# A change to a kernel

A Trainium2 kernel in raw Bass. Each change is traced through the code before it is run; then its result is given, and at the end why.

## The inputs

From the reference program:

~~~python
kernel_name = 'mk_cond_resid_d2_seqx_r8_1a7272'
~~~

The reference program's inputs, by name, type and shape:

~~~text
x: float32 [32, 32, 256]
cond_2048: float32 [32, 256]
L1_cond_ada_w: float32 [256, 1536]
L1_cond_ada_b: float32 [1536]
L1_cond_qkv_w: float32 [256, 6144]
L1_cond_qkv_b: float32 [6144]
L1_cond_out_w: float32 [2048, 256]
L1_cond_out_b: float32 [256]
L1_cond_ffn_w1: float32 [256, 1024]
L1_cond_ffn_b1: float32 [1024]
L1_cond_ffn_w2: float32 [1024, 256]
L1_cond_ffn_b2: float32 [256]
~~~

## The kernel

This version passes the check below. Parts that the changes do not touch are left out, as marked.

~~~python
from contextlib import ExitStack
import concourse.bass as bass
from concourse import mybir
F32 = mybir.dt.float32
F32R = mybir.dt.float32r
ALU = mybir.AluOpType
ACT = mybir.ActivationFunctionType
AX_X = mybir.AxisListType.X
P = 128
HALVES = 2
EPS = 1e-6
def cond_resid_block_kernel(nc, x, cond, ada_w, ada_b, qkv_w, qkv_b, out_w, out_b,
                            ffn_w1, ffn_b1, ffn_w2, ffn_b2, out):
    B, T, C = x.shape
    TOK = B * T
    CT = C // P
    INNER = out_w.shape[0]
    NH = INNER // P
    GH = 4
    NG = NH // GH
    NU = HALVES * NG
    HT = TOK // HALVES
    TG = HT // P
    QB = P // T
    MLP = ffn_w1.shape[1]
    MT = MLP // P
    ADA = ada_w.shape[1] // P
    SCALE = float(P) ** -0.5
    PIECE = 512
    UB = 2 * GH + TG
    assert B == T and 2 * CT * B == P
    assert T == 32 and HT == PIECE and GH * P == PIECE and CT == 2 and MT == 8 and NG == 4
    B_QKV, B_ADA = 0, 3 * NH
    B_V = 2 * NH
    B_OUT = B_ADA + ADA
    B_F1 = B_OUT + CT
    B_F2 = B_F1 + MT
    NBIAS = B_F2 + CT
    SHIFT1, SCALE1, GATE1, SHIFT2, SCALE2, GATE2 = range(6)
    ADA1 = 2 * CT
    CHUNKS = [(0, HT // 2), (HT // 2, HT // 2), (HT, HT)]
    NC = len(CHUNKS)
    NORMS = CHUNKS + [(0, HT), (HT, HT)]
    PE_LAGS = [[13] + [lag for pair in zip(range(31, 22, -1), range(14, 23)) for lag in pair], list(range(14, 17))]
    DVE_LAGS = [[j for j in range(T) if j not in lags] for lags in PE_LAGS]
    DIAG_LAGS = PE_LAGS[0]
    ND = len(DIAG_LAGS) * CT
    BY_ACT = [(d, ct) for d in range(len(DIAG_LAGS)) for ct in range(CT) if ct == 0 or d % 2]
    BY_POOL = [(d, 1) for d in range(0, len(DIAG_LAGS), 2)]
    STEPS_BEFORE = [0, CT * len(DVE_LAGS[0])]
    with ExitStack() as ctx:
        def sb(name, shape, dt=F32):
            return ctx.enter_context(nc.sbuf_tensor(name, shape, dt))
        def sem(name):
            return ctx.enter_context(nc.semaphore(name))
        x0 = sb("x0", [P, CT, TOK])
        xc = sb("xc", [P, CT, TOK])
        x1h = sb("x1h", [P, CT, TOK], F32R)
# ... lines 59 to 64 left out
        with nc.sbuf_tensor("xtok", [P, 2 * TG, C], F32) as xtok:
# ... lines 66 to 68 left out
        pt = sb("pt", [P, GH, TG, P])
        oh = sb("oh", [P, GH, HT], F32R)
        ol = sb("ol", [P, GH, HT], F32R)
        sd = sb("sd", [P, PIECE])
        pe_ = sb("pexp", [P, PIECE])
        pn = sb("pnorm", [P, PIECE])
        ident = sb("ident", [P, P])
        ones = sb("ones", [P, P])
        ones_r = sb("ones_r", [P, P], F32R)
# ... lines 78 to 85 left out
        rc = sb("rc", [P, GH * TG])
        ve = sb("ve", [P, TG])
        rs = sb("rs", [P, TG])
        rsh = sb("rsh", [P, TG], F32R)
        rsl = sb("rsl", [P, TG], F32R)
        mhalf = sb("mhalf", [P, TG])
        vt = sb("vt", [P, TG, T])
        with nc.sbuf_tensor("diag", [P, ND, P], F32) as diag, \
                nc.sbuf_tensor("adaw", [P, CT, ada_w.shape[1]], F32) as adaw:
            pass
        hh = sb("hh", [P, MT, HT], F32R)
        hl = sb("hl", [P, MT, HT], F32R)
        q_sb = pool[:, 0:2048].rearrange("p (h t) -> p h t", h=GH)
        k_sb = pool[:, 2048:4096].rearrange("p (h t) -> p h t", h=GH)
        v_sb = pool[:, 4096:6144].rearrange("p (g n) -> p g n", g=TG)
        late_raw = yacc[:, :, 0:PIECE]
        hf = q_sb
        sq2 = k_sb
        otok = v_sb
        banks = [ctx.enter_context(nc.psum_tensor(f"bank{i}", [P, 512], F32)) for i in range(8)]
        PB, S_BANK, OB, YB = banks[0:3], banks[3], banks[4:6], banks[6:8]
        s_x = [sem(f"x_chunk{n}_loaded") for n in range(NC)]
        s_row = [sem("cond_loaded"), sem("biases_loaded")]
        s_adaw = [sem("adaw_first_loaded"), sem("adaw_rest_loaded")]
        s_raw = [sem(f"raw_{n}_loaded") for n in ("q", "k", "v", "o")]
        s_const, s_id0, s_zero = sem("constants_set"), sem("ident_zeroed"), sem("pt_zeroed")
        s_condt, s_cond = sem("cond_transposed"), sem("cond_copied")
        s_bt, s_btc = sem("biases_transposed"), sem("biases_copied")
        s_xt = sem("x_transposed")
        s_xe = [sem("x_copied_v"), sem("x_copied_a"), sem("x_half1_copied")]
        s_diag = [sem("diagonals_by_scalar"), sem("diagonals_by_gpsimd")]
        s_cpe, s_cdve = sem("conv_pe_done"), sem("conv_dve_steps")
        s_cfirst = sem("conv_first_lag_first_quarter")
        s_adap, s_adac, s_adax = sem("ada_product"), sem("ada_rows_copied"), sem("ada_transposed")
        s_adat = sem("ada_steps")
        s_ones_r, s_mhi, s_mlo = sem("ones_rounded"), sem("mean_input_high"), sem("mean_input_low")
        s_in, s_mean, s_xm, s_sq = sem("ln_input"), sem("ln_mean"), sem("ln_centred"), sem("ln_squares")
        s_var, s_ve, s_rs, s_rb = sem("ln_var"), sem("ln_var_eps"), sem("ln_rstd"), sem("ln_rstd_spread")
        s_vt = sem("ln_var_transposed")
        s_rh, s_rl, s_rd = sem("ln_rstd_high"), sem("ln_rstd_low"), sem("ln_rstd_on_diagonal")
        s_sc, s_mod, s_x1f = sem("ln_scaled"), sem("ln_normed"), sem("x1_full")
        s_hi, s_lo = sem("x1_high"), sem("x1_low")
        s_whi = [sem(f"{n}_weights_high") for n in ("q", "k", "v", "o")]
        s_wlo = [sem(f"{n}_weights_low") for n in ("q", "k", "v", "o")]
        s_proj, s_ev = sem("projections"), sem("projections_copied")
        s_s, s_mx, s_sd, s_e = sem("scores"), sem("score_max"), sem("scores_less_max"), sem("exps")
        s_sum, s_rc, s_pn, s_pt = sem("exp_sums"), sem("sum_recips"), sem("probs"), sem("probs_transposed")
        s_pv, s_ohi, s_olo = sem("attn_out"), sem("attn_out_high"), sem("attn_out_low")
        s_y = sem("out_proj")
        s_res, s_xs, s_gt = sem("residual_gated"), sem("residuals_summed"), sem("ffn_gated")
        s_f1, s_hf, s_hhi = sem("ffn_hidden"), sem("gelu_done"), sem("hidden_high")
        s_hlo = (sem("hidden_low_even"), sem("hidden_low_odd"))
        s_f2, s_fin, s_ft = sem("ffn_out"), sem("result_ready"), sem("result_transposed")
        s_fe = (sem("result_copied_v"), sem("result_copied_a"))
        s_out = sem("stored")
        s_late, s_latehi, s_latelo = sem("late_raw_loaded"), sem("late_weights_high"), sem("late_weights_low")
        def part(t, ct, span):
            return t[:, ct, span[0]:span[0] + span[1]]
        def half(t, ct, n):
            return part(t, ct, (n * HT, HT))
        def by_batch(ap):
            return ap.rearrange("p (b t) -> p b t", t=T)
        def ada(chunk, ct, span):
            b0, nb = span[0] // T, span[1] // T
            return adaT[:, CT * chunk + ct, b0:b0 + nb].unsqueeze(2).to_broadcast([P, nb, T])
        def ln_in(n, ct):
            return part(xc if n < NC else yacc, ct, NORMS[n])
        def ln_c(n, ct):
            return part(yacc if n < NC else x0, ct, NORMS[n])
        def ln_sq(n, ct):
            if n < NC:
                return part(x0, ct, NORMS[n])
            return half(x0, ct, 1) if n == NC else sq2[:, ct, :]
        STAT_BANK = [S_BANK, S_BANK, S_BANK, S_BANK, OB[0]]
        CONV_BANK = [YB, OB]
        ADA_PARTS = [(0, ADA1), (ADA1, 2 * ADA1), (2 * ADA1, ADA)]
        ADA_ROWS = [PB[0][:, 0:P], S_BANK[:, 0:P], S_BANK[:, P:2 * P]]
        ADA_BANKS = [PB[0][:, P:2 * P], S_BANK[:, 2 * P:3 * P], S_BANK[:, 3 * P:4 * P]]
        ADA_STEPS = [1, 3, 4]
        ALL, FRONT, BACK = slice(0, HT), slice(0, HT // 2), slice(HT // 2, HT)
        FFN2_PIECES = [(0, 0, YB[0][:, ALL], ALL), (0, 1, YB[1][:, ALL], ALL), (1, 0, YB[0][:, ALL], ALL),
                       (1, 1, YB[1][:, FRONT], FRONT), (1, 1, PB[0][:, FRONT], BACK)]
        LAST_BANKS = [OB[0], PB[1]]
        x_v = x.rearrange("(n q) t c -> (q t) n c", q=QB)
        out_v = out.rearrange("(n q) t c -> (q t) n c", q=QB)
        qkv_v = qkv_w.rearrange("(k p) n -> p k n", p=P)
        block = ctx.enter_context(nc.Block())
        @block.sync
        def _(sp):
            def load_x(n):
                t0, nt = CHUNKS[n][0] // P, CHUNKS[n][1] // P
                sp.dma_start(xtok[:, t0:t0 + nt, :], x_v[:, t0:t0 + nt, :]).then_inc(s_x[n], 16)
            def load_adaw(i, c0, c1):
                sp.dma_start(adaw[:, :, c0:c1], ada_w.rearrange("(k p) n -> p k n", p=P)[:, :, c0:c1])\
                    .then_inc(s_adaw[i], 16)
            def load_qkv(U, i):
                if U:
                    sp.wait_ge(s_wlo[i], 2 * U)
                c0 = (U % NG) * PIECE + i * INNER
                sp.dma_start(raw[:, 1024 * i:1024 * (i + 1)].rearrange("p (k n) -> p k n", k=CT),
                             qkv_v[:, :, c0:c0 + PIECE]).then_inc(s_raw[i], 16)
            def load_out(U):
                if U:
                    sp.wait_ge(s_wlo[3], 2 * U)
                r0 = (U % NG) * PIECE
                sp.dma_start(raw[:, 3072:4096].rearrange("p (h n) -> p h n", h=GH),
                             out_w[r0:r0 + PIECE, :].rearrange("(h p) n -> p h n", p=P)).then_inc(s_raw[3], 16)
            load_x(0)
            load_x(1)
            load_adaw(0, 0, ADA1 * P)
            load_x(2)
            for at, src in ((B_QKV, qkv_b), (B_ADA, ada_b), (B_OUT, out_b), (B_F1, ffn_b1), (B_F2, ffn_b2)):
                n = src.shape[0] // P
                sp.dma_start(rows[at:at + n, :], src.rearrange("(n p) -> n p", p=P)).then_inc(s_row[1], 16)
            for i in range(3):
                load_qkv(0, i)
            load_out(0)
            load_adaw(1, ADA1 * P, ADA * P)
            for U in range(1, NU):
                for i in range(3):
                    load_qkv(U, i)
                load_out(U)
            w1_v = ffn_w1.rearrange("(k p) n -> p k n", p=P)
            w2_v = ffn_w2.rearrange("(k p) n -> p k n", p=P)
            for i in range(3):
                if i == 2:
                    sp.wait_ge(s_xs, CT)
                    for c in range(CT):
                        sp.dma_start(late_raw[:, c, :].rearrange("p (k n) -> p k n", k=2),
                                     w2_v[:, 4 + 2 * c:6 + 2 * c, :]).then_inc(s_late, 16)
                sp.wait_ge(s_wlo[i], 2 * NU)
                dst = raw[:, 1024 * i:1024 * (i + 1)]
                if i < 2:
                    sp.dma_start(dst, w1_v[:, i, :]).then_inc(s_raw[i], 16)
                else:
                    sp.dma_start(dst.rearrange("p (k n) -> p k n", k=4), w2_v[:, 0:4, :]).then_inc(s_raw[i], 16)
            def store(n, c0, c1):
                sp.dma_start(out_v[:, 2 * n:2 * n + 2, c0:c1],
                             otok[:, n, :].rearrange("p (m c) -> p m c", c=C)[:, :, c0:c1]).then_inc(s_out, 16)
            sp.wait_ge(s_fe[0], 1)
            store(0, 0, C)
            sp.wait_ge(s_fe[1], 1)
            store(1, 0, C)
            sp.wait_ge(s_fe[1], 2)
            store(3, 0, P)
            sp.wait_ge(s_fe[1], 3)
            store(2, 0, C)
            sp.wait_ge(s_fe[0], 2)
            sp.wait_ge(s_fe[1], 4)
            store(3, P, C)
            sp.wait_ge(s_out, 16 * 5)
        @block.gpsimd
        def _(g):
            g.memset(ident[:, :], 0.0).then_inc(s_id0, 1)
            g.wait_ge(s_id0, 1)
            g.affine_select(out=ident[:, :], in_=ident[:, :], compare_op=ALU.not_equal, fill=1.0,
                            base=0, pattern=[[-1, P]], channel_multiplier=1).then_inc(s_const, 1)
            g.memset(ones[:, :], 1.0 / C).then_inc(s_const, 1)
            g.memset(mhalf[:, :], -0.5).then_inc(s_const, 1)
            g.wait_ge(s_const, 3)
            g.wait_ge(s_cond, 1)
            for d, ct in BY_POOL:
                j = DIAG_LAGS[d]
                g.tensor_scalar(diag[:, CT * d + ct, :], ident[:, :], condT[:, ct, T - 1 - j:T - j], 0.0,
                                ALU.mult, ALU.add).then_inc(s_diag[1], 1)
            def low_part(U, p):
                i, cols = p // 2, slice(PIECE * p, PIECE * (p + 1))
                g.wait_ge(s_whi[i], 2 * U + p % 2 + 1)
                g.tensor_tensor(wl[:, cols], raw[:, cols], wh[:, cols].bitcast(F32), ALU.subtract)\
                    .then_inc(s_wlo[i], 1)
            def low_parts(U, i):
                low_part(U, 2 * i)
                low_part(U, 2 * i + 1)
            def rstd(n):
                nt = NORMS[n][1] // P
                at = (slice(0, P), slice(0, nt)) if n == 0 else (slice(0, T * nt), slice(0, TG))
                g.wait_ge(s_ve, n + 1)
                g.tensor_tensor(rs[at], ve[at], mhalf[at], ALU.pow).then_inc(s_rs, 1)
                if n in (2, 3):
                    g.wait_ge(s_rd, 2 * (n - 1))
# ... lines 266 to 278 left out
            for U in range(1, NU):
# ... lines 280 to 291 left out
                low_parts(U + 1, 2)
            def hidden_low(n, m):
                g.wait_ge(s_hhi, MT * n + m + 1)
                g.tensor_tensor(hl[:, m, :], hf[:, m % 4, :], hh[:, m, :].bitcast(F32), ALU.subtract)\
                    .then_inc(s_hlo[0], 1)
            for m in (0, 2):
                hidden_low(0, m)
            g.wait_ge(s_mlo, CT * 3)
            for m in (4, 6):
                hidden_low(0, m)
            rstd(4)
            for m in (0, 2, 4, 6):
                hidden_low(1, m)
        @block.scalar
        def _(a):
            a.dma_start(crow[:, :], cond).then_inc(s_row[0], 16)
            def high_parts(U, i):
                a.wait_ge(s_raw[i], 16 * (U + 1))
                if U and i < 3:
                    a.wait_ge(s_proj, UB * (U - 1) + (4 * (i + 1) if U > 1 else 6 + 2 * (i + 1)))
                elif U:
                    a.wait_ge(s_y, CT * U)
                for p in (2 * i, 2 * i + 1):
                    cols = slice(PIECE * p, PIECE * (p + 1))
                    a.activation(wh[:, cols], raw[:, cols], ACT.Copy).then_inc(s_whi[i], 1)
            def diagonals(n0, n1):
                for d, ct in BY_ACT[n0:n1]:
                    j = DIAG_LAGS[d]
                    a.activation(diag[:, CT * d + ct, :], ident[:, :], ACT.Copy,
                                 scale=condT[:, ct, T - 1 - j:T - j]).then_inc(s_diag[0], 1)
            a.wait_ge(s_const, 3)
            a.activation(rs[:, :], mhalf[:, :], ACT.Copy)
            a.wait_ge(s_cond, 1)
            diagonals(0, 2)
            for n in range(2):
                a.wait_ge(s_xt, n + 1)
                a.activation(part(x0, 1, CHUNKS[n]), (OB, YB)[n][1][:, 0:256], ACT.Copy).then_inc(s_xe[1], 1)
            diagonals(2, 20)
            for ct in range(CT):
                a.wait_ge(s_xt, 3 + ct)
                a.activation(half(x0, ct, 1), OB[ct][:, :], ACT.Copy).then_inc(s_xe[2], 1)
            diagonals(20, len(BY_ACT))
            a.wait_ge(s_adap, 1)
            a.activation(ada_rows[:, 0:P], ADA_ROWS[0], ACT.Copy).then_inc(s_adac, 1)
            a.wait_ge(s_bt, 1)
            a.activation(bT[:, :], PB[2][:, 0:NBIAS], ACT.Copy).then_inc(s_btc, 1)
            for i in range(3):
                high_parts(0, i)
            def squares(n):
                for ct in range(CT):
                    a.wait_ge(s_xm, CT * n + ct + 1)
                    a.activation(ln_sq(n, ct), ln_c(n, ct), ACT.Square).then_inc(s_sq, 1)
            def mean_high(n, ct):
                a.wait_ge(s_in, CT * n + ct + 1)
                a.activation(part(x1h, ct, NORMS[n]), ln_in(n, ct), ACT.Copy).then_inc(s_mhi, 1)
            def x1_high(n):
                for ct in range(CT):
                    a.wait_ge(s_x1f, CT * n + ct + 1)
                    a.activation(part(x1h, ct, NORMS[n]), ln_c(n, ct), ACT.Copy).then_inc(s_hi, 1)
            def bias(U, w, h):
                row = B_QKV + NH * w + GH * (U % NG) + h
                return bT[:, row:row + 1]
            def evac(U, j):
                a.wait_ge(s_proj, UB * U + j + 1)
                src = PB[j % 3][:, :]
                if j < 2 * GH:
                    a.activation((q_sb if j < GH else k_sb)[:, j % GH, :], src, ACT.Identity,
                                 bias=bias(U, j // GH, j % GH)).then_inc(s_ev, 1)
                else:
                    a.activation(v_sb[:, j - 2 * GH, :], src, ACT.Copy).then_inc(s_ev, 1)
            def evac_chunk(j):
                chunk, i = divmod(j, 6)
# ... lines 364 to 372 left out
                else:
                    a.activation(v_sb[:, t0 // P + i - 4, :], PB[j % 3][:, :], ACT.Copy).then_inc(s_ev, 1)
            def exps(U):
                a.wait_ge(s_sd, U + 1)
                a.activation(pe_[:, :], sd[:, :], ACT.Exp, scale=SCALE).then_inc(s_e, 1)
            def o_high(U, h):
                a.wait_ge(s_pv, GH * U + h + 1)
                a.activation(oh[:, h, :], OB[h % 2][:, :], ACT.Identity, bias=bias(U, 2, h)).then_inc(s_ohi, 1)
            squares(0)
            x1_high(0)
# ... lines 383 to 387 left out
            x1_high(1)
            a.activation(ones_r[:, :], ones[:, :], ACT.Copy).then_inc(s_ones_r, 1)
            for j in range(3, UB):
                if j == UB - 1:
# ... lines 392 to 398 left out
            for U in range(1, NU):
                for j in range(4):
                    evac(U, j)
                if U == 1:
                    a.wait_ge(s_adap, 3)
                    a.wait_ge(s_adax, 1)
                    a.activation(ada_rows[:, :], S_BANK[:, 0:2 * P], ACT.Copy).then_inc(s_adac, 1)
                o_high(U - 1, 0)
                o_high(U - 1, 1)
# ... lines 408 to 415 left out
                if U == NU - 1:
                    a.wait_ge(s_late, 16 * CT)
                    for i in range(CT):
                        a.activation(late_hi[:, i, :], late_raw[:, i, :], ACT.Copy)\
                            .then_inc(s_latehi, 1)
                if U == 3:
# ... lines 422 to 435 left out
            def hidden(n, m):
                a.wait_ge(s_f1, MT * n + m + 1)
                if MT * n + m >= 4:
                    a.wait_ge(s_hlo[m % 2], (MT * n + m - 4) // 2 + 1)
                a.activation(hf[:, m % 4, :], PB[m % 3][:, :], ACT.Gelu,
                             bias=bT[:, B_F1 + m:B_F1 + m + 1]).then_inc(s_hf, 1)
                a.wait_ge(s_hf, MT * n + m + 1)
                a.activation(hh[:, m, :], hf[:, m % 4, :], ACT.Copy).then_inc(s_hhi, 1)
            hidden(0, 0)
            hidden(0, 1)
            o_high(NU - 1, 0)
            hidden(0, 2)
            o_high(NU - 1, 1)
            hidden(0, 3)
            o_high(NU - 1, 2)
            o_high(NU - 1, 3)
            hidden(0, 4)
            mean_high(4, 0)
            mean_high(4, 1)
            hidden(0, 5)
            hidden(0, 6)
            squares(4)
            hidden(0, 7)
            x1_high(4)
            for m in range(MT):
                hidden(1, m)
            a.wait_ge(s_ft, 2)
            a.activation(otok[:, 1, :], OB[1][:, :], ACT.Copy).then_inc(s_fe[1], 1)
            back = otok[:, 3, :].rearrange("p (m c) -> p m c", c=C)
            a.wait_ge(s_ft, 3)
            a.activation(back[:, :, 0:P], OB[1][:, 0:2 * P].rearrange("p (m c) -> p m c", c=P), ACT.Copy)\
                .then_inc(s_fe[1], 1)
            a.wait_ge(s_ft, 4)
            a.activation(otok[:, 2, :], S_BANK[:, :], ACT.Copy).then_inc(s_fe[1], 1)
            a.wait_ge(s_ft, 6)
            a.activation(back[:, 1, P:C], LAST_BANKS[1][:, 0:P], ACT.Copy).then_inc(s_fe[1], 1)
        @block.vector
        def _(v):
            v.wait_ge(s_condt, 1)
            v.tensor_copy(condT[:, :, :], S_BANK[:, 0:CT * B].rearrange("p (k b) -> p k b", k=CT))\
                .then_inc(s_cond, 1)
            def first_lag(n):
                v.wait_ge(s_xe[0], n + 1)
                xs = part(x0, 0, CHUNKS[n])
                v.scalar_tensor_tensor(out=part(xc, 0, CHUNKS[n]), in0=xs, scalar=condT[:, 0, T - 1:T], in1=xs,
                                       op0=ALU.mult, op1=ALU.add).then_inc((s_cfirst, s_cdve)[n], 1)
            for n in range(2):
                v.wait_ge(s_xt, n + 1)
                v.tensor_copy(part(x0, 0, CHUNKS[n]), (OB, YB)[n][0][:, 0:256]).then_inc(s_xe[0], 1)
                if n == 0:
                    v.wait_ge(s_cond, 1)
                    first_lag(0)
            def conv(n, i0, i1):
                for i in range(i0, i1):
                    j = DVE_LAGS[n][i]
                    for ct in range(CT):
                        if n == 0 and i == 0 and ct == 0:
                            first_lag(1)
                            continue
                        xs = by_batch(half(x0, ct, n))
                        acc = by_batch(half(xc, ct, n))
                        w = condT[:, ct, T - 1 - j:T - j]
                        if n == 0 and i == 1 and ct == 0:
# ... lines 499 to 501 left out
                        m = v.scalar_tensor_tensor(out=acc[:, :, j:], in0=xs[:, :, :T - j], scalar=w,
                                                   in1=(acc if i else xs)[:, :, j:], op0=ALU.mult, op1=ALU.add)
                        if n == 1 and i == len(DVE_LAGS[1]) - 1:
                            m.then_inc(s_in, 1)
                        else:
                            m.then_inc(s_cdve, 1)
            def conv_sum(n):
                v.wait_ge(s_cdve, STEPS_BEFORE[1])
                j = PE_LAGS[0][0]
                for ct in range(CT):
                    v.wait_ge(s_cpe, ct + 1)
                    acc = by_batch(part(xc, ct, CHUNKS[n]))[:, :, j:]
                    v.tensor_tensor(acc, acc, by_batch(CONV_BANK[0][ct][:, :])[:, 8 * n:8 * n + 8, j:], ALU.add)\
                        .then_inc(s_in, 1)
            def conv_sum_half1():
                j = PE_LAGS[1][0]
                for ct in range(CT):
                    v.wait_ge(s_cpe, CT + ct + 1)
                    v.wait_ge(s_cdve, STEPS_BEFORE[1] + ct + 1)
                    acc = by_batch(half(xc, ct, 1))[:, :, j:]
                    v.tensor_tensor(acc, acc, by_batch(CONV_BANK[1][ct][:, :])[:, :, j:], ALU.add)\
                        .then_inc(s_cdve, 1)
            def centre(n):
                v.wait_ge(s_mean, n + 1)
                v.wait_ge(s_in, CT * (n + 1))
                for ct in range(CT):
                    v.tensor_tensor(ln_c(n, ct), ln_in(n, ct), STAT_BANK[n][:, 0:NORMS[n][1]], ALU.subtract)\
                        .then_inc(s_xm, 1)
            def scale_up(n):
                for ct in range(CT):
                    v.wait_ge(s_sq, CT * n + ct + 1)
                    c = by_batch(ln_c(n, ct))
                    v.tensor_tensor(c, c, ada(SCALE1 if n < NC else SCALE2, ct, NORMS[n]), ALU.mult)\
                        .then_inc(s_sc, 1)
            def var_eps(n):
                v.wait_ge(s_var, n + 1)
                strips = T * (NORMS[n][1] // P)
                if n == 0:
                    nt = NORMS[n][1] // P
                    v.tensor_scalar(ve[:, 0:nt], STAT_BANK[n][:, 0:nt], EPS, None, ALU.add).then_inc(s_ve, 1)
                else:
                    v.transpose(vt[0:strips], STAT_BANK[n][0:strips, 0:P].rearrange("p (k r) -> p k r", r=T))\
                        .then_inc(s_vt, 1)
                    v.wait_ge(s_vt, n)
                    v.tensor_scalar(ve[0:strips, :], vt[0:strips, :, 0:1].rearrange("p k r -> p (k r)"), EPS, None,
                                    ALU.add).then_inc(s_ve, 1)
            def rstd_diagonal(n):
# ... lines 549 to 551 left out
                v.scalar_tensor_tensor(out=rsl[:, :], in0=rs[:, :], scalar=float(C), in1=rsh[:, :].bitcast(F32),
                                       op0=ALU.mult, op1=ALU.subtract).then_inc(s_rl, 1)
                eye = ident[:, :].rearrange("p (t r) -> p t r", r=T).unsqueeze(2).to_broadcast([P, TG, TG, T])
                for t, r in ((x1h, rsh), (x1l, rsl)):
                    if r is rsl:
# ... lines 557 to 560 left out
            def norm(n):
                v.wait_ge(s_rb, n + 1)
                v.wait_ge(s_sc, CT * (n + 1))
                for ct in range(CT):
                    v.tensor_tensor(ln_c(n, ct), ln_c(n, ct), STAT_BANK[n][:, 0:NORMS[n][1]], ALU.mult)\
                        .then_inc(s_mod, 1)
            def shift(n):
                for ct in range(CT):
                    v.wait_ge(s_mod, CT * n + ct + 1)
                    c = by_batch(ln_c(n, ct))
                    v.tensor_tensor(c, c, ada(SHIFT1 if n < NC else SHIFT2, ct, NORMS[n]), ALU.add)\
                        .then_inc(s_x1f, 1)
            def mean_low(n):
                for ct in range(CT):
                    v.wait_ge(s_mhi, CT * (n - 2) + ct + 1)
                    v.tensor_tensor(part(x1l, ct, NORMS[n]), ln_in(n, ct),
                                    part(x1h, ct, NORMS[n]).bitcast(F32), ALU.subtract).then_inc(s_mlo, 1)
            def x1_low(n):
                for ct in range(CT):
                    v.wait_ge(s_hi, CT * n + ct + 1)
                    v.tensor_tensor(part(x1l, ct, NORMS[n]), ln_c(n, ct),
                                    part(x1h, ct, NORMS[n]).bitcast(F32), ALU.subtract).then_inc(s_lo, 1)
            def modulation(i):
                (m0, m1), n = ADA_PARTS[i], ADA_PARTS[i][1] - ADA_PARTS[i][0]
                v.wait_ge(s_adax, 3 if i else 1)
                v.tensor_tensor(adaT[:, m0:m1, :], ADA_BANKS[i][:, 0:n * B].rearrange("p (m b) -> p m b", b=B),
                                bT[:, B_ADA + m0:B_ADA + m1].unsqueeze(2).to_broadcast([P, n, B]),
                                ALU.add).then_inc(s_adat, 1)
            def one_plus(i, scale):
                v.wait_ge(s_adat, ADA_STEPS[i])
                sc = adaT[:, CT * scale:CT * (scale + 1), :]
                v.tensor_scalar(sc, sc, 1.0, None, ALU.add).then_inc(s_adat, 1)
                v.wait_ge(s_adat, ADA_STEPS[i] + 1)
            def softmax_front(U):
                scores = S_BANK[:, :].rearrange("p (n k) -> p n k", k=T)
                v.wait_ge(s_s, U + 1)
                v.tensor_reduce(mx[:, :], scores, AX_X, ALU.max).then_inc(s_mx, 1)
                v.wait_ge(s_mx, U + 1)
                v.tensor_tensor(sd[:, :].rearrange("p (n k) -> p n k", k=T), scores,
                                mx[:, :].unsqueeze(2).to_broadcast([P, GH * TG, T]), ALU.subtract)\
                    .then_inc(s_sd, 1)
            def softmax_probs(U):
                e3 = pe_[:, :].rearrange("p (n k) -> p n k", k=T)
                v.wait_ge(s_e, U + 1)
                v.tensor_reduce(sm[:, :], e3, AX_X, ALU.add).then_inc(s_sum, 1)
                v.wait_ge(s_sum, U + 1)
                v.reciprocal(rc[:, :], sm[:, :]).then_inc(s_rc, 1)
                v.wait_ge(s_rc, U + 1)
                v.tensor_tensor(pn[:, :].rearrange("p (n k) -> p n k", k=T), e3,
                                rc[:, :].unsqueeze(2).to_broadcast([P, GH * TG, T]), ALU.mult)\
                    .then_inc(s_pn, 1)
            def softmax_transpose(U, heads=slice(0, GH)):
                v.wait_ge(s_pn, U + 1)
                cols = slice(heads.start * TG * T, heads.stop * TG * T)
                for b in range(QB):
                    rows_b = slice(T * b, T * (b + 1))
                    dst = pt[rows_b, heads, :, T * b:T * (b + 1)].rearrange("p h g q -> p (h g) q")
                    v.transpose(dst, pn[rows_b, cols].rearrange("p (n k) -> p n k", k=T)).then_inc(s_pt, 1)
            def o_low(U, h):
                v.wait_ge(s_ohi, GH * U + h + 1)
                row = B_V + GH * (U % NG) + h
                v.scalar_tensor_tensor(out=ol[:, h, :], in0=OB[h % 2][:, :], scalar=bT[:, row:row + 1],
                                       in1=oh[:, h, :].bitcast(F32), op0=ALU.add, op1=ALU.subtract)\
                    .then_inc(s_olo, 1)
            def residual(n):
                span = NORMS[NC + n]
                for ct in range(CT):
                    v.wait_ge(s_y, CT * (NG * (n + 1) - 1) + ct + 1)
                    y = by_batch(half(yacc, ct, n))
                    v.scalar_tensor_tensor(out=y, in0=by_batch(YB[ct][:, :]),
                                           scalar=bT[:, B_OUT + ct:B_OUT + ct + 1],
                                           in1=ada(GATE1, ct, span), op0=ALU.add, op1=ALU.mult).then_inc(s_res, 1)
                for ct in range(CT):
                    v.wait_ge(s_res, CT * n + ct + 1)
                    v.tensor_tensor(half(yacc, ct, n), half(yacc, ct, n), half(xc, ct, n), ALU.add)\
                        .then_inc(s_in, 1)
            def residual_sum(n):
                for ct in range(CT):
                    v.wait_ge(s_in, CT * (NC + n) + ct + 1)
                    v.tensor_tensor(half(xc, ct, n), half(xc, ct, n), half(yacc, ct, n), ALU.add)\
                        .then_inc(s_xs, 1)
# ... lines 642 to 690 left out
            o_low(1, 3)
            conv(1, 22, len(DVE_LAGS[1]))
            mean_low(2)
            softmax_front(2)
# ... lines 695 to 742 left out
            softmax_transpose(7, slice(2, GH))
            def hidden_low(n, m):
                v.wait_ge(s_hhi, MT * n + m + 1)
                v.tensor_tensor(hl[:, m, :], hf[:, m % 4, :], hh[:, m, :].bitcast(F32), ALU.subtract)\
                    .then_inc(s_hlo[1], 1)
            hidden_low(0, 1)
            o_low(7, 0)
            o_low(7, 1)
            hidden_low(0, 3)
            o_low(7, 2)
            o_low(7, 3)
            residual(1)
            mean_low(4)
            hidden_low(0, 5)
            centre(4)
            scale_up(4)
            hidden_low(0, 7)
            var_eps(4)
            norm(4)
            shift(4)
            x1_low(4)
            residual_sum(1)
            def gated(piece):
                n, ct, bank, toks = FFN2_PIECES[piece]
                span = (n * HT + toks.start, toks.stop - toks.start)
                dst = part(x0, ct, span)
                v.wait_ge(s_f2, piece + 1)
                v.scalar_tensor_tensor(out=by_batch(dst), in0=by_batch(bank),
                                       scalar=bT[:, B_F2 + ct:B_F2 + ct + 1],
                                       in1=ada(GATE2, ct, span), op0=ALU.add, op1=ALU.mult)\
                    .then_inc(s_gt, 1)
                if piece < 4:
                    v.wait_ge(s_gt, piece + 1)
                    v.wait_ge(s_xs, CT * n + ct + 1)
                    v.tensor_tensor(dst, dst, part(xc, ct, span), ALU.add).then_inc(s_fin, 1)
            gated(0)
            gated(1)
            for m in (1, 3, 5, 7):
                hidden_low(1, m)
            v.wait_ge(s_ft, 1)
            v.tensor_copy(otok[:, 0, :], S_BANK[:, :]).then_inc(s_fe[0], 1)
            gated(2)
            gated(3)
            gated(4)
            v.wait_ge(s_ft, 5)
            v.tensor_copy(otok[:, 3, P:C], LAST_BANKS[0][:, 0:P]).then_inc(s_fe[0], 1)
        @block.tensor
        def _(pe):
            def idle_products(count):
                for _ in range(count):
                    pe.matmul(PB[1][:, 0:P], ident[:, :], ones[:, :], start=True, stop=True)
            def short_idle_products(count):
                for _ in range(count):
                    pe.matmul(PB[1][0:T, 0:P // 2], ident[:, 0:T], ones[:, 0:P // 2], start=True, stop=True)
            pe.wait_ge(s_const, 2)
            idle_products(4)
            pe.wait_ge(s_row[0], 16)
            for ct in range(CT):
                m = pe.transpose(S_BANK[:, B * ct:B * (ct + 1)], crow[:, ct * P:(ct + 1) * P], ident[0:B, 0:B])
            m.then_inc(s_condt, 1)
            for n in range(2):
                t0, nt = CHUNKS[n][0] // P, CHUNKS[n][1] // P
                pe.wait_ge(s_x[n], 16)
                for ct in range(CT):
                    for t in range(nt):
                        m = pe.transpose((OB, YB)[n][ct][:, t * P:(t + 1) * P], xtok[:, t0 + t, ct * P:(ct + 1) * P], ident[:, :])
                m.then_inc(s_xt, 1)
            idle_products(3)
            def conv(n, i0, i1):
                last = len(PE_LAGS[n]) - 1
                for i in range(i0, i1):
                    j = PE_LAGS[n][i]
                    d = DIAG_LAGS.index(j)
                    for ct in range(CT):
                        if (d, ct) in BY_POOL:
                            pe.wait_ge(s_diag[1], BY_POOL.index((d, ct)) + 1)
                        else:
                            pe.wait_ge(s_diag[0], BY_ACT.index((d, ct)) + 1)
                        xs = by_batch(half(x0, ct, n))
                        m = pe.matmul(by_batch(CONV_BANK[n][ct][:, :])[:, :, j:], diag[:, CT * d + ct, :],
                                      xs[:, :, :T - j], start=(i == 0), stop=(i == last))
                        if i == last:
# ... lines 825 to 854 left out
            def spread(n):
                if n in (2, 3):
                    for i, t in enumerate((x1h, x1l)):
                        pe.wait_ge(s_rd, 2 * (n - 2) + i + 1)
                        m = pe.matmul(STAT_BANK[n][:, :], ones_r[:, :], part(t, 0, NORMS[n]),
                                      start=(i == 0), stop=(i == 1))
                    m.then_inc(s_rb, 1)
                    return
                pe.wait_ge(s_rs, n + 1)
                nt = NORMS[n][1] // P
                for k in range(nt if n == 0 else TG):
                    if n == 0:
                        dst, rows_n = STAT_BANK[n][:, k * P:(k + 1) * P], P
                    else:
                        dst = STAT_BANK[n][:, 0:P * nt].rearrange("p (t k r) -> p k t r", t=nt, r=T)[:, k]
                        rows_n = T * nt
                    m = pe.matmul(dst, rs[0:rows_n, k:k + 1].to_broadcast([rows_n, P]), ident[0:rows_n, 0:rows_n],
                                  start=True, stop=True)
                m.then_inc(s_rb, 1)
            def modulation(i):
                m0, m1 = ADA_PARTS[i]
                for kt in range(CT):
                    for c in range(m0, m1):
                        r0 = B * (c - m0)
                        m = pe.matmul(ADA_ROWS[i][r0:r0 + B, :], condT[:, kt, :], adaw[:, kt, c * P:(c + 1) * P],
                                      start=(kt == 0), stop=(kt == CT - 1))
                m.then_inc(s_adap, 1)
            def modulation_turned(i):
                pe.wait_ge(s_adac, 2 if i else 1)
                rows_at = P * (i - 1) if i else 0
                pe.transpose(ADA_BANKS[i], ada_rows[:, rows_at:rows_at + P], ident[:, :]).then_inc(s_adax, 1)
            def three(dst, w_cols, act, start, stop):
                a_hi, a_lo = act
                pe.matmul(dst, wl[:, w_cols], a_hi, start=start, stop=False)
                pe.matmul(dst, wh[:, w_cols], a_lo, start=False, stop=False)
                return pe.matmul(dst, wh[:, w_cols], a_hi, start=False, stop=stop)
            def v_tile(dst, t0):
                tk = slice(t0, t0 + P)
                for kt in range(CT):
                    wc = slice(2048 + PIECE * kt, 2048 + PIECE * (kt + 1))
                    pe.matmul(dst, x1l[:, kt, tk], wh[:, wc], start=(kt == 0), stop=False)
                    pe.matmul(dst, x1h[:, kt, tk], wl[:, wc], start=False, stop=False)
                    m = pe.matmul(dst, x1h[:, kt, tk], wh[:, wc], start=False, stop=(kt == CT - 1))
                return m
            def project(U, js):
                n = U // NG
                toks = slice(n * HT, (n + 1) * HT)
                for j in js:
                    if j % GH == 0:
# ... lines 904 to 906 left out
                    if j < 2 * GH:
                        for kt in range(CT):
                            c0 = 1024 * (j // GH) + PIECE * kt + P * (j % GH)
                            m = three(dst, slice(c0, c0 + P), (x1h[:, kt, toks], x1l[:, kt, toks]),
                                      kt == 0, kt == CT - 1)
                    else:
                        m = v_tile(dst, n * HT + P * (j - 2 * GH))
                    m.then_inc(s_proj, 1)
            def project_chunk(chunk, tiles):
# ... lines 916 to 944 left out
            def scores(U):
                pe.wait_ge(s_ev, UB * U + (2 * GH if U else 10))
                if U:
                    pe.wait_ge(s_sd, U)
                for h in range(GH):
                    for t in range(TG):
                        for b in range(QB):
                            c = t * P + b * T
                            m = pe.matmul(S_BANK[b * T:(b + 1) * T, (h * TG + t) * T:(h * TG + t + 1) * T],
                                          q_sb[:, h, c:c + T], k_sb[:, h, c:c + T], start=True, stop=True)
                m.then_inc(s_s, 1)
            def attend(U, h):
# ... lines 957 to 965 left out
                for t in range(TG):
                    m = pe.matmul(OB[h % 2][:, t * P:(t + 1) * P], v_sb[:, t, h * P:(h + 1) * P],
                                  pt[:, h, t, :], start=True, stop=True)
                m.then_inc(s_pv, 1)
            def out_proj(U, h):
# ... lines 971 to 976 left out
                for ct in range(CT):
                    c0 = 3072 + C * h + P * ct
                    m = three(YB[ct][:, :], slice(c0, c0 + P), (oh[:, h, :], ol[:, h, :]),
                              g == 0 and h == 0, g == NG - 1 and h == GH - 1)
                    if h == GH - 1:
# ... lines 982 to 986 left out
            for ct in range(CT):
                for t in range(TG):
                    m = pe.transpose(OB[ct][:, t * P:(t + 1) * P], xtok[:, TG + t, ct * P:(ct + 1) * P], ident[:, :])
                m.then_inc(s_xt, 1)
            conv(0, 6, 10)
# ... lines 992 to 994 left out
            pe.wait_ge(s_row[1], 16 * 5)
            pe.transpose(PB[2][:, 0:NBIAS], rows[:, :], ident[0:NBIAS, 0:NBIAS]).then_inc(s_bt, 1)
            conv(0, 14, 16)
            modulation_turned(0)
            conv(0, 16, len(PE_LAGS[0]))
            short_idle_products(8)
            mean(0)
# ... lines 1002 to 1057 left out
            def ffn1(n, tiles):
                toks = slice(n * HT, (n + 1) * HT)
                for i in tiles:
                    if i == 0:
                        pe.wait_ge(s_lo, CT * (NC + n + 1))
                        pe.wait_ge(s_wlo[0], 2 * NU + 2)
                        pe.wait_ge(s_wlo[1], 2 * NU + 2)
                    if n == 0 and i < 3:
                        pe.wait_ge(s_ev, UB * NU - 2 + i)
                    else:
                        pe.wait_ge(s_hf, MT * n + i - 2)
                    for kt in range(CT):
                        c0 = MLP * kt + P * i
                        m = three(PB[i % 3][:, :], slice(c0, c0 + P), (x1h[:, kt, toks], x1l[:, kt, toks]),
                                  kt == 0, kt == CT - 1)
                    m.then_inc(s_f1, 1)
            def ffn2(piece, k):
                n, ct, bank, toks = FFN2_PIECES[piece]
                pe.wait_ge(s_hlo[k % 2], (MT * n + k) // 2 + 1)
                if k < MT // 2:
                    c0 = 2048 + C * k + P * ct
                    w_hi, w_lo = wh[:, c0:c0 + P], wl[:, c0:c0 + P]
                else:
                    i, c0 = (k - 4) // 2, C * (k % 2) + P * ct
                    w_hi, w_lo = late_hi[:, i, c0:c0 + P], late_lo[:, i, c0:c0 + P]
                pe.matmul(bank, w_lo, hh[:, k, toks], start=(k == 0), stop=False)
                pe.matmul(bank, w_hi, hl[:, k, toks], start=False, stop=False)
                m = pe.matmul(bank, w_hi, hh[:, k, toks], start=False, stop=(k == MT - 1))
                if k == MT - 1:
                    m.then_inc(s_f2, 1)
            def result_transposes(n, pair, cts):
                bank = (S_BANK, OB[1])[pair]
                width = P * len(cts)
                for i in range(2):
                    for ct in cts:
                        t, at = 2 * pair + i, width * i + P * (ct - cts[0])
                        m = pe.transpose(bank[:, at:at + P], half(x0, ct, n)[:, t * P:(t + 1) * P], ident[:, :])
                m.then_inc(s_ft, 1)
            def last_tiles(t, first):
                src = part(xc if first else x0, 1, (HT, HT))
                m = pe.matmul(LAST_BANKS[t][:, 0:P], src[:, P * (t + 2):P * (t + 3)], ident[:, :],
                              start=first, stop=not first)
                if not first:
                    m.then_inc(s_ft, 1)
            last = NU - 1
            ffn1(0, (0, 1, 2))
            attend(last, 0)
            attend(last, 1)
            ffn1(0, (3,))
            attend(last, 2)
            out_proj(last, 0)
            attend(last, 3)
            for h in (1, 2, 3):
                out_proj(last, h)
            ffn1(0, (4, 5, 6, 7))
            mean(4)
            pe.wait_ge(s_wlo[2], 2 * NU + 2)
            pe.wait_ge(s_res, CT * HALVES)
            for k in range(MT):
                if k == MT // 2:
                    pe.wait_ge(s_latelo, CT)
                ffn2(0, k)
                ffn2(1, k)
                if k == 1:
                    var(4)
                if k == 3:
                    spread(4)
            ffn1(1, range(MT))
            pe.wait_ge(s_fin, CT)
            result_transposes(0, 0, (0, 1))
            result_transposes(0, 1, (0, 1))
            for piece in (2, 3):
                for k in range(MT):
                    ffn2(piece, k)
            for k in range(MT):
                ffn2(4, k)
                if k == 1:
                    pe.wait_ge(s_fin, CT + 1)
                    pe.wait_ge(s_fe[1], 1)
                    result_transposes(1, 1, (0,))
                if k == 3:
                    pe.wait_ge(s_xs, CT * HALVES)
                    last_tiles(0, True)
                    last_tiles(1, True)
                if k == MT - 3:
                    pe.wait_ge(s_fin, CT + 2)
                    pe.wait_ge(s_fe[0], 1)
                    result_transposes(1, 0, (0, 1))
            pe.wait_ge(s_gt, len(FFN2_PIECES))
            last_tiles(0, False)
            last_tiles(1, False)
_INS = ['x', 'cond_2048', 'L1_cond_ada_w', 'L1_cond_ada_b', 'L1_cond_qkv_w', 'L1_cond_qkv_b', 'L1_cond_out_w',
        'L1_cond_out_b', 'L1_cond_ffn_w1', 'L1_cond_ffn_b1', 'L1_cond_ffn_w2', 'L1_cond_ffn_b2']
_OUTS = [((32, 32, 256), 'float32')]
def kernel(**inputs):
    import numpy as _np
    import concourse.bacc as _bacc
    from concourse import mybir as _mybir
    from concourse.bass_utils import run_bass_kernel_spmd as _run
    nc = _bacc.Bacc("TRN2", target_bir_lowering=False, num_devices=1)
    arrays, args = {}, []
    for name in _INS:
        a = _np.ascontiguousarray(inputs[name])
        arrays[f"in_{name}_dram"] = a
        args.append(nc.dram_tensor(f"in_{name}_dram", a.shape, _mybir.dt.from_np(a.dtype), kind="ExternalInput").ap())
    for i, (shape, dtype) in enumerate(_OUTS):
        dt = _mybir.dt.from_np(_np.dtype(dtype))
        args.append(nc.dram_tensor(f"out_{i}_dram", shape, dt, kind="ExternalOutput").ap())
    cond_resid_block_kernel(nc, *args)
    r = _run(nc, [arrays], core_ids=[0])
    got = tuple(r.results[0][f"out_{i}_dram"] for i in range(len(_OUTS)))
    return got[0]
~~~

## The check

Each version is built for the chip and then run in the instruction-level simulator with its race detector on. The run must end, and the outputs must be finite and agree with the reference within bounds. A version can fail by a data race, a semaphore race, a deadlock, NaN or inf, wrong values, a read of memory that it has not written, or a refusal by the build. The simulator fills memory that was never written with NaN and refuses most reads of bytes that still belong to an earlier tile.

## Change 1, to the kernel above

~~~diff
--- before.py
+++ after.py
@@ -101,7 +101,7 @@
         late_raw = yacc[:, :, 0:PIECE]
         hf = q_sb
         sq2 = k_sb
-        otok = v_sb
+        turned = v_sb
         banks = [ctx.enter_context(nc.psum_tensor(f"bank{i}", [P, 512], F32)) for i in range(8)]
         PB, S_BANK, OB, YB = banks[0:3], banks[3], banks[4:6], banks[6:8]
         s_x = [sem(f"x_chunk{n}_loaded") for n in range(NC)]
@@ -135,8 +135,9 @@
         s_res, s_xs, s_gt = sem("residual_gated"), sem("residuals_summed"), sem("ffn_gated")
         s_f1, s_hf, s_hhi = sem("ffn_hidden"), sem("gelu_done"), sem("hidden_high")
         s_hlo = (sem("hidden_low_even"), sem("hidden_low_odd"))
-        s_f2, s_fin, s_ft = sem("ffn_out"), sem("result_ready"), sem("result_transposed")
-        s_fe = (sem("result_copied_v"), sem("result_copied_a"))
+        s_f2, s_fin, s_ft = sem("ffn_out"), sem("result_ready"), sem("last_tiles_transposed")
+        s_turn = sem("result_blocks_turned")
+        s_fe = (sem("last_tile_copied_v"), sem("last_tile_copied_a"))
         s_out = sem("stored")
         s_late, s_latehi, s_latelo = sem("late_raw_loaded"), sem("late_weights_high"), sem("late_weights_low")
         def part(t, ct, span):
@@ -169,6 +170,12 @@
         x_v = x.rearrange("(n q) t c -> (q t) n c", q=QB)
         out_v = out.rearrange("(n q) t c -> (q t) n c", q=QB)
         qkv_v = qkv_w.rearrange("(k p) n -> p k n", p=P)
+        def store_blocks(eng, n, ct, i, toks):
+            b0, b1 = (n * HT + toks.start) // T, (n * HT + toks.stop) // T
+            c0 = ct * P + T * i
+            eng.dma_start(out[b0:b1, :, c0:c0 + T].rearrange("b t c -> t b c"),
+                          turned[T * i:T * (i + 1), CT * n + ct, toks].rearrange("t (b c) -> t b c", c=T))\
+                .then_inc(s_out, 16)
         block = ctx.enter_context(nc.Block())
         @block.sync
         def _(sp):
@@ -219,21 +226,15 @@
                     sp.dma_start(dst, w1_v[:, i, :]).then_inc(s_raw[i], 16)
                 else:
                     sp.dma_start(dst.rearrange("p (k n) -> p k n", k=4), w2_v[:, 0:4, :]).then_inc(s_raw[i], 16)
-            def store(n, c0, c1):
-                sp.dma_start(out_v[:, 2 * n:2 * n + 2, c0:c1],
-                             otok[:, n, :].rearrange("p (m c) -> p m c", c=C)[:, :, c0:c1]).then_inc(s_out, 16)
+            for n, ct in ((0, 0), (0, 1), (1, 0)):
+                sp.wait_ge(s_turn, CT * n + ct + 1)
+                for i in range(P // T):
+                    store_blocks(sp, n, ct, i, ALL)
             sp.wait_ge(s_fe[0], 1)
-            store(0, 0, C)
             sp.wait_ge(s_fe[1], 1)
-            store(1, 0, C)
-            sp.wait_ge(s_fe[1], 2)
-            store(3, 0, P)
-            sp.wait_ge(s_fe[1], 3)
-            store(2, 0, C)
-            sp.wait_ge(s_fe[0], 2)
-            sp.wait_ge(s_fe[1], 4)
-            store(3, P, C)
-            sp.wait_ge(s_out, 16 * 5)
+            sp.dma_start(out_v[:, 3 * CT:, P:C], turned[:, 3, BACK].rearrange("p (m c) -> p m c", c=P))\
+                .then_inc(s_out, 16)
+            sp.wait_ge(s_out, 16 * (4 * P // T + 1))
         @block.gpsimd
         def _(g):
             g.memset(ident[:, :], 0.0).then_inc(s_id0, 1)
@@ -459,16 +460,11 @@
             x1_high(4)
             for m in range(MT):
                 hidden(1, m)
+            a.wait_ge(s_turn, 4)
+            for i in range(P // T):
+                store_blocks(a, 1, 1, i, FRONT)
             a.wait_ge(s_ft, 2)
-            a.activation(otok[:, 1, :], OB[1][:, :], ACT.Copy).then_inc(s_fe[1], 1)
-            back = otok[:, 3, :].rearrange("p (m c) -> p m c", c=C)
-            a.wait_ge(s_ft, 3)
-            a.activation(back[:, :, 0:P], OB[1][:, 0:2 * P].rearrange("p (m c) -> p m c", c=P), ACT.Copy)\
-                .then_inc(s_fe[1], 1)
-            a.wait_ge(s_ft, 4)
-            a.activation(otok[:, 2, :], S_BANK[:, :], ACT.Copy).then_inc(s_fe[1], 1)
-            a.wait_ge(s_ft, 6)
-            a.activation(back[:, 1, P:C], LAST_BANKS[1][:, 0:P], ACT.Copy).then_inc(s_fe[1], 1)
+            a.activation(turned[:, 3, HT - P:HT], LAST_BANKS[1][:, 0:P], ACT.Copy).then_inc(s_fe[1], 1)
         @block.vector
         def _(v):
             v.wait_ge(s_condt, 1)
@@ -775,17 +771,26 @@
                     v.wait_ge(s_gt, piece + 1)
                     v.wait_ge(s_xs, CT * n + ct + 1)
                     v.tensor_tensor(dst, dst, part(xc, ct, span), ALU.add).then_inc(s_fin, 1)
+            def turn(piece):
+                n, ct, bank, toks = FFN2_PIECES[piece]
+                v.wait_ge(s_fin, piece + 1)
+                v.transpose(turned[:, CT * n + ct, toks].rearrange("p (b c) -> p b c", c=T),
+                            by_batch(half(x0, ct, n)[:, toks])).then_inc(s_turn, 1)
             gated(0)
             gated(1)
-            for m in (1, 3, 5, 7):
-                hidden_low(1, m)
+            hidden_low(1, 1)
+            turn(0)
+            hidden_low(1, 3)
+            turn(1)
+            hidden_low(1, 5)
+            hidden_low(1, 7)
+            gated(2)
+            turn(2)
+            gated(3)
+            turn(3)
+            gated(4)
             v.wait_ge(s_ft, 1)
-            v.tensor_copy(otok[:, 0, :], S_BANK[:, :]).then_inc(s_fe[0], 1)
-            gated(2)
-            gated(3)
-            gated(4)
-            v.wait_ge(s_ft, 5)
-            v.tensor_copy(otok[:, 3, P:C], LAST_BANKS[0][:, 0:P]).then_inc(s_fe[0], 1)
+            v.tensor_copy(turned[:, 3, HT // 2:HT - P], LAST_BANKS[0][:, 0:P]).then_inc(s_fe[0], 1)
         @block.tensor
         def _(pe):
             def idle_products(count):
@@ -1085,14 +1090,6 @@
                 m = pe.matmul(bank, w_hi, hh[:, k, toks], start=False, stop=(k == MT - 1))
                 if k == MT - 1:
                     m.then_inc(s_f2, 1)
-            def result_transposes(n, pair, cts):
-                bank = (S_BANK, OB[1])[pair]
-                width = P * len(cts)
-                for i in range(2):
-                    for ct in cts:
-                        t, at = 2 * pair + i, width * i + P * (ct - cts[0])
-                        m = pe.transpose(bank[:, at:at + P], half(x0, ct, n)[:, t * P:(t + 1) * P], ident[:, :])
-                m.then_inc(s_ft, 1)
             def last_tiles(t, first):
                 src = part(xc if first else x0, 1, (HT, HT))
                 m = pe.matmul(LAST_BANKS[t][:, 0:P], src[:, P * (t + 2):P * (t + 3)], ident[:, :],
@@ -1123,26 +1120,15 @@
                 if k == 3:
                     spread(4)
             ffn1(1, range(MT))
-            pe.wait_ge(s_fin, CT)
-            result_transposes(0, 0, (0, 1))
-            result_transposes(0, 1, (0, 1))
             for piece in (2, 3):
                 for k in range(MT):
                     ffn2(piece, k)
             for k in range(MT):
                 ffn2(4, k)
-                if k == 1:
-                    pe.wait_ge(s_fin, CT + 1)
-                    pe.wait_ge(s_fe[1], 1)
-                    result_transposes(1, 1, (0,))
                 if k == 3:
                     pe.wait_ge(s_xs, CT * HALVES)
                     last_tiles(0, True)
                     last_tiles(1, True)
-                if k == MT - 3:
-                    pe.wait_ge(s_fin, CT + 2)
-                    pe.wait_ge(s_fe[0], 1)
-                    result_transposes(1, 0, (0, 1))
             pe.wait_ge(s_gt, len(FFN2_PIECES))
             last_tiles(0, False)
             last_tiles(1, False)
~~~

### Trace

1. The diff, hunk by hunk.
   - `otok = v_sb` becomes `turned = v_sb`: pool columns 4096:6144, viewed [128, 4, 512].
   - `s_turn` is added. `s_ft` and `s_fe` keep their names and get new labels.
   - `store_blocks` is added: DRAM `out` in 32-channel blocks, read from `turned`, with `s_out` +16.
   - SP: the five stores become 12 block stores gated by `s_turn`, one tail store gated by `s_fe`, and a final `s_out` wait.
   - ACT: three result copies are removed. A wait on `s_turn` 4, four block stores and one copy of `LAST_BANKS[1]` remain.
   - DVE: `turn(piece)` is added, the tail is reordered and the `S_BANK` copy is removed.
   - PE: `result_transposes` is removed together with its waits on `s_fin` and `s_fe`.

2. `turn` and `store_blocks`: are the indices right? For piece 0 the input is `by_batch(half(x0, 0, 0)[:, ALL])`, [128, 16, 32], and the output is `turned[:, 0, ALL]`, [128, 16, 32]. A DVE transpose works on independent 32×32 blocks (the Trainium skill, VectorE page). So `turned[32i+t, 0, 32b+c]` holds channel 32i+c of token 32b+t. `store_blocks` with i=2 reads partitions 64:96 as (t, b, c) and writes `out[0:16, :, 64:96]` as (t, b, c), which matches. For (1, 1, FRONT), b0 = 512/32 = 16 and b1 = 768/32 = 24; the source is 32 partitions × 8 × 32, so sizes agree. The last dimension is contiguous on both sides, and partitions come from dim 0 only. Both operands of `turn` are fp32 in SBUF and start at partition 0. Values and legality close.

3. The tail store: `out_v[:, 6:, P:C]` is [128, 2, 128], and `turned[:, 3, 256:512]` viewed (m c) is [128, 2, 128]. `LAST_BANKS[0]` takes tokens 256:384 of half 1, which is tile 6, into columns 256:384. `LAST_BANKS[1]` takes tile 7 into 384:512. With the four FRONT block stores, slot 3 is fully covered and no output range is written twice.

4. `s_out` count: SP issues 3 × 4 + 1 = 13 DMAs and ACT issues 4, in all 17. The wait is 16 × (4·128//32 + 1) = 16 × 17 = 272, so only all 17 completions meet it. There is no smaller wait on `s_out`, so shared increments cannot be mistaken for each other.

5. `s_turn` and `s_fin`: DVE calls `turn(0..3)`, which wait for `s_fin` 1, 2, 3, 4. Each value is produced by the earlier `gated` of that number on the same engine. SP waits for `s_turn` 1, 2, 3 and ACT for 4. Then PE's `last_tiles` need `s_gt` 5, DVE gives it from `gated(4)`, and `s_ft` 1 and 2 release the two copies. No wait depends on a later instruction of its own queue, so no cycle appears.

6. Does `turn(0)` overwrite live bytes of `v_sb`? The last reader is `attend(7, 3)` on PE, incrementing `s_pv`. `o_high(7, 3)` waits for that, `o_low(7, 3)` waits for `s_ohi`, and it precedes `turn(0)` on DVE. `hf` and `sq2` lie in other pool columns. This closes.

7. The removed PE waits must be listed with what they protected. `pe.wait_ge(s_fin, CT)` stood before piece 2. Piece 0 and piece 2 of `FFN2_PIECES` both use `YB[0][:, ALL]`; pieces 1 and 3 use `YB[1]`. DVE reads `YB[0]` in `gated(0)`: `in0=by_batch(bank)`. The second instruction of `gated(0)` gave `s_fin` 1 and that of `gated(1)` gave 2, after `s_gt` waits on the PSUM reads. The old wait therefore held back the next write of `YB[0]`. Question: does another edge still do so?

8. The new PE order is `ffn2(1, 7)`, `ffn1(1, 0..7)`, then `ffn2(2, 0)`, whose first matmul writes `YB[0]` with start=True. Candidate edges follow.
   - `ffn1(1, 0)` waits for `s_lo` ≥ 2·5 = 10, given by `x1_low(4)`. On DVE that is before `residual_sum(1)` and `gated(0)`, so it says nothing about `gated(0)`. The `s_wlo` waits concern weights.
   - `ffn1(1, i)` waits for `s_hf` ≥ 8 + i − 2: 6 at i=0, 10 at i=4, 13 at i=7. Value 13 means `hidden(1, 4)` has run.
   - `hidden(1, m)` waits for `s_hlo[m%2]` ≥ (m+4)//2+1. For m=1 that is 3 and for m=3 it is 4 on `s_hlo[1]`; the fourth increment is `hidden_low(0, 7)` on DVE, before `var_eps(4)`. For m=0, 2, 4 it is 3, 4, 5 on `s_hlo[0]`, all from GpSimd.
   - `ffn2(2, 0)` waits for `s_hlo[0]` ≥ (8+0)//2+1 = 5. The fifth is GpSimd's `hidden_low(1, 0)`, which waits for `s_hhi` 9 from `hidden(1, 0)`.

9. The GpSimd chain before it: `hidden_low(0, 0)`, `(0, 2)`, `s_mlo`, `(0, 4)`, `(0, 6)`, `rstd(4)` behind `s_ve`. All the DVE events there precede `gated(0)`. The first later DVE event that PE awaits is `s_hlo[1]` 5, `hidden_low(1, 1)`, which `hidden(1, 5)` and `ffn2(2, 1)` await. That is k=1, after the three k=0 matmuls have written `YB[0]`. Thus nothing orders the `gated(0)` read before those three writes.

10. In usual timing `gated(0)` starts at `s_f2` 1, while PE still has 48 matmuls of `ffn1(1)`, so the read probably finishes early. Time is not an order: engines synchronise only through semaphores, and a TensorE write meeting a VectorE access in one bank and quadrant is a collision (the Trainium skill, PSUM page). The lines of `gated`, `ffn1`, `ffn2`, `hidden` and both `hidden_low` are all printed, so no left-out line enters this path.

11. The other banks. Piece 3 writes `YB[1]` after `ffn2(2, 1)` waited for `hidden_low(1, 1)`, which follows `gated(1)`, so it is ordered. `OB[0]` for `last_tiles(0, True)` follows `s_xs` 4, after `norm(4)` read it. `PB[1]` follows `ffn2(2, 7)`, whose `s_hlo[1]` 8 comes after the GELU of `hidden(1, 7)`. `S_BANK` is no longer rewritten.

12. Weighing: indices, counts, liveness of `v_sb` and the waits among queues all hold. The one fault is the lost order between DVE's `gated(0)` read of `YB[0]` and PE's k=0 writes of piece 2, left when `pe.wait_ge(s_fin, CT)` went with the transposes. The values would probably be right in simulated time, but the race detector is expected to report the unordered pair.

Verdict before the run: it fails with a data race (chance of passing: 9 in 100).

### Result

The version failed with a data race.

~~~text
PsumBankConflict: PSUM bank conflict (core 0): PE WRITE(bank6) and the earlier DVE READ(bank6) both use PSUM bank 6, partitions 0-31, and nothing orders them: the earlier instruction is DVE instruction #297 and engine PE is only synchronized with DVE instructions through #294.
Prior Instruction I-1528 : DVE TensorScalarPtr wait:S[ffn_out]>=1 out=[dt.float32@x0_set:[[2048, 128], [1, 512]]] in=[dt.float32@bank6_set:[[512, 128], [1, 512]], dt.float32@bT_set+70:[[72, 128], [1, 1]], dt.float32@adaT_set+320:[[384, 128], [1, 16], [0, 32]]] op0=AluOpType.add reverse0=False op1=AluOpType.mult reverse1=False apply_transpose=False is_tensor_scalar_addr=False is_scalar_tensor_tensor=True is_tensor_tensor_scan=False negate_second_output=False  update:S[ffn_gated]++1
Current Instruction I-3697 :  PE Matmult wait:S[hidden_low_even]>=5 out=[dt.float32@bank6_set:[[512, 128], [1, 512]]] in=[dt.float32r@hh_set:[[4096, 128], [1, 512]], dt.float32r@wl_set+2048:[[4096, 128], [1, 128]]] start_tensor_calc=True stop_tensor_calc=False tile_size=(128, 128) tile_position=(0, 0) 
~~~

## Why change 1 failed

Another version passed the same check. Against the failing version:

~~~diff
--- before.py
+++ after.py
@@ -1120,6 +1120,7 @@
                 if k == 3:
                     spread(4)
             ffn1(1, range(MT))
+            pe.wait_ge(s_gt, CT)
             for piece in (2, 3):
                 for k in range(MT):
                     ffn2(piece, k)
~~~

Bank 6 is `YB[0]`, since `YB` is `banks[6:8]`. Pieces 0 and 2 of `FFN2_PIECES` both use `YB[0][:, ALL]`. DVE reads it in `gated(0)` through `in0=by_batch(bank)` (I-1528, waiting for `ffn_out` 1). PE writes it again in `ffn2(2, 0)` with start true (I-3697).

Change 1 deleted `pe.wait_ge(s_fin, CT)` along with the transposes. That wait was the protection in the passing kernel, because `s_fin` 2 comes after the PSUM reads of `gated(0)` and `gated(1)`.

What remains for PE is `s_lo` 10 from `x1_low(4)`. After it DVE issues the two `residual_sum(1)` instructions and then the read. This fits "only synchronized with DVE instructions through #294" against #297. I-3697's own wait, `hidden_low_even` 5, is met by GpSimd's `hidden_low(1, 0)`, which follows no DVE work from `gated(0)` onward.

The repair `pe.wait_ge(s_gt, CT)` waits for the increments attached to the reads of `gated(0)` and `gated(1)`, so it cures the fault.

The deciding rule is the message's: nothing orders the pair. The Trainium skill's PSUM page says the hardware does not arbitrate such accesses, and an overlap raises `PSUM_COLLISION` and spoils the read. A run on a chip could therefore end with that error or with wrong values. The intervening `ffn1` products make overlap unlikely in usual timing (not run).

The trace in hindsight. The forecast was right. Steps 7 to 9 decided it: the lost `s_fin` wait, `s_lo` 10 ending at `x1_low(4)`, and `s_hlo[0]` 5 coming from GpSimd, which is exactly the wait printed on I-3697. The figures recount: 17 stores give 272, `s_hf` 13 is `hidden(1, 4)`, and `ffn1(1)` has 48 products. The likely timing in step 10 is a guess on which the finding does not rest. The pass with one wait added supports the closings in steps 2 to 6 and 11 for that version as the simulator sees it.

To carry over. When a change removes PE work that copied or transposed results, check whether a wait removed with it also kept the next matmul from rewriting a PSUM bank that VectorE still reads, and trace every remaining semaphore path from that read to that write.
